# A change to a kernel

A Trainium2 kernel in raw Bass. Each change is traced through the code before it is run; then its result is given, and at the end why.

## The inputs

The reference program's inputs, by name, type and shape:

~~~text
x: float32 [2048, 256]
adj: float32 [2048, 2048]
L0_gnn_W1: float32 [256, 256]
L0_gnn_b1: float32 [256]
L0_gnn_W3: float32 [256, 256]
L0_gnn_b3: float32 [256]
L0_gnn_Wf: float32 [256, 256]
L0_gnn_bf: float32 [256]
L0_ffn_gate_w: float32 [256, 8]
L0_ffn_W1: float32 [8, 256, 1024]
L0_ffn_W2: float32 [8, 1024, 256]
L0_ffn_W3: float32 [8, 256, 1024]
~~~

## The kernel

This version passes the check below. Parts that the changes do not touch are left out, as marked.

~~~python
import concourse.bass as bass
from concourse import mybir
from concourse.alu_op_type import AluOpType as ALU
from contextlib import ExitStack
F32 = mybir.dt.float32
F32R = mybir.dt.float32r
BF16 = mybir.dt.bfloat16
I32 = mybir.dt.int32
U32 = mybir.dt.uint32
ACT = mybir.ActivationFunctionType
AX = mybir.AxisListType
def gnn_and_routed_ffn(nc, x, adj, W1, b1, W3, b3, Wf, bf, gate_w, EW1, EW2, EW3, out):
    P = nc.NUM_PARTITIONS
    N, D = x.shape
    E, _, H = EW1.shape
    KD = D // P
    KH = H // P
    NT = N // P
    CT = 4
    NC = NT // CT
    CW = CT * P
    TOPK = 2
    TILES = (TOPK * N + E * (P - 1)) // P
    EPS = 1e-5
    HW = 512
    RING = 3
    YR = 3
# ... lines 28 to 33 stand in the diff
            return ctx.enter_context(nc.semaphore(name))
        KB = 1024
        arena = ctx.enter_context(nc.sbuf_tensor("arena", [P, 202 * KB // 4], F32))
        base = 16512
        def at(name, shape, dtype, kb):
            return nc.alloc_sbuf_tensor_at(name, shape, dtype, offset=base + int(kb * KB))
# ... lines 40 to 42 left out
        z2 = at("z2", [P, NT - CT, D], F32, 160)
        W1s = at("W1s", [P, 2, KD, D], F32R, 172)
        aT = at("aT", [P, 2, KD, CW], F32R, 176)
        x_res = at("x_res", [P, CT, D], F32, 160)
# ... lines 47 to 54 stand in the diff
        hT = at("hT", [P, 2, KD, CW], F32, 176)
        hTs = at("hTs", [P, 2, KD, CW], F32R, 176)
        hTf = at("hTf", [P, 2, KD, CW], F32, 176)
# ... lines 58 to 64 stand in the diff
        ew = at("ew", [P, 2 * EWS], F32R, 24)
        xg = at("xg", [P, TILES, D], F32, 120)
        heT = at("heT", [P, 2, KH, P], F32R, 160)
        he = at("he", [P, H], F32, 168)
# ... lines 69 to 72 left out
        def sb(name, shape, dt):
            return ctx.enter_context(nc.sbuf_tensor(name, shape, dt))
        ident = sb("ident", [P, P], F32)
        iota = sb("iota", [P, P], F32)
# ... lines 77 to 83 left out
        pcol = sb("pcol", [P, 1], F32)
        idx = sb("idx", [P, TILES], I32)
        wt = sb("wt", [P, TILES], F32)
        idx_st = sb("idx_st", [P, YR, 1], I32)
        used = [0]
        def cut(*shape):
            n = 1
            for s in shape:
                n *= s
            v = route[:, used[0]:used[0] + n]
            used[0] += n
            if len(shape) == 1:
                return v
            names = " ".join("abcd"[:len(shape)])
            return v.rearrange(f"p ({names}) -> p {names}", **dict(zip("abcd", shape)))
# ... lines 99 to 103 left out
        ix8 = cut(CT, E).bitcast(U32)
        oh = cut(2, CT, E)
        ohpos = cut(2, CT, E)
        idxf = cut(2, CT)
# ... lines 108 to 142 stand in the diff
        sel_p = bank[1][:, 0:TILES]
# ... lines 144 to 155 stand in the diff
        xe_p = bank[7]
        s_const = sem("s_const")
        s_zero = sem("s_zero")
        s_x = [sem(f"s_x_in{g}") for g in range(NC)]
# ... lines 160 to 171 left out
        s_a = sem("s_aT_hi")
# ... lines 173 to 179 left out
        s_lo = sem("s_ring_lo")
        s_adjT = sem("s_adjT")
        s_mm = sem("s_adj_products")
# ... lines 183 to 196 left out
        s_bf = sem("s_bf_parts")
        s_dlt = sem("s_gap")
        s_idxf = sem("s_choices")
# ... lines 200 to 212 stand in the diff
        s_slots = sem("s_slots")
        s_raw = [sem(f"s_raw{i}") for i in range(3)]
        s_ew = sem("s_expert_w")
        s_xg = [sem(f"s_xg{i}") for i in range(YR)]
# ... lines 217 to 225 left out
        s_helo = sem("s_heT_lo")
        s_yp = sem("s_y_psum")
# ... lines 228 to 236 stand in the diff
            return isinstance(v, int)
        def expert_load(sp, e, n):
# ... lines 239 to 241 left out
            sp.dma_start(w_raw[:, n, :].rearrange("p (k d) -> p k d", k=k), one).then_inc(s_raw[n], 16)
        def ew_part(buf, n, lo):
            o = buf * EWS
            if n == 2:
                return ew[:, o + 8 * H + 2 * H * lo:o + 8 * H + 2 * H * (lo + 1)]
            v = ew[:, o + 4 * H * lo:o + 4 * H * (lo + 1)].rearrange("p (k d) -> p k d", k=KD)
            return v[:, :, n * H:(n + 1) * H]
        def raw_part(n):
            raw = w_raw[:, n, :]
            return raw if n == 2 else raw.rearrange("p (k d) -> p k d", k=KD)
# ... lines 252 to 257 stand in the diff
                with engine.If(fill == buf + 1):
                    third(e + 1, buf, n)
        @block.sync
        def _(sp):
            xv = x.rearrange("(t p) d -> p t d", p=P)
            adj_rows = adj.rearrange("(t p) n -> t p n", p=P)
            def x_load(g):
                sp.dma_start(x_in[:, CT * g:CT * (g + 1), :], xv[:, CT * g:CT * (g + 1), :]).then_inc(s_x[g], 16)
            def weight_load(i, w, done):
                sp.dma_start(Wg[:, i, :, :], w.rearrange("(k p) d -> p k d", p=P)).then_inc(done, 16)
            x_load(0)
            weight_load(0, W1, s_w1)
            for t in range(NT):
                if t >= 2:
                    sp.wait_ge(s_adj[t % 2], 16 * (t // 2))
                if CT <= t < CT + NC - 1:
                    x_load(t - CT + 1)
                if t == CT + NC:
# ... lines 276 to 280 left out
                    for i in range(2):
                        sp.dma_start(bf_in[i:i + 1, :], bf.rearrange("(o d) -> o d", o=1)).then_inc(s_w, 16)
                    sp.dma_start(gw[:, :, :], gate_w.rearrange("(k p) e -> p k e", p=P)).then_inc(s_w, 16)
                if t == NT - 2:
                    sp.wait_ge(s_zlo, NT)
                sp.dma_start(adj_s[:, t, :], adj_rows[t, :, :]).then_inc(s_adj[t % 2], 16)
            def residual(c):
                sp.dma_start(x_res[:, :, :], xv[:, CT * c:CT * (c + 1), :]).then_inc(s_xres, 16)
            sp.wait_ge(s_zlo, NT + CT)
# ... lines 290 to 292 left out
            for c in range(NC):
                sp.wait_ge(s_x1, CT * (c + 1))
                sp.dma_start(ov[:, CT * c:CT * (c + 1), :], x1[:, :, :]).then_inc(s_x1st, 16)
                sp.wait_ge(s_xn1, CT * (c + 1))
                sp.dma_start(tv[:, CT * c:CT * (c + 1), :], xn1[:, :, :]).then_inc(s_xn1st, 16)
                if c + 1 < NC:
                    sp.wait_ge(s_xn1st, 16 * (c + 1))
                    sp.wait_ge(s_xtp, CT * (c + 1))
                    residual(c + 1)
                if c == 0:
                    for n in range(3):
                        expert_load(sp, 0, n)
                if c == NC - 2:
# ... lines 306 to 311 stand in the diff
                    expert_load(sp, e, n)
        @block.gpsimd
        def _(pool):
            own = [0]
            def settle(ins):
                own[0] += 1
                ins.then_inc(s_pool, 1)
                pool.wait_ge(s_pool, own[0])
            settle(nc.gpsimd.memset(ident[:, :], 0.0))
            nc.gpsimd.affine_select(out=ident[:, :], in_=ident[:, :], compare_op=ALU.not_equal, fill=1.0, base=0,
                                    pattern=[[-1, P]], channel_multiplier=1).then_inc(s_const, 1)
            nc.gpsimd.memset(zero_rows[:, :], 0.0).then_inc(s_const, 1)
            settle(nc.gpsimd.memset(ones_b[:, :], 1.0))
            settle(nc.gpsimd.affine_select(out=tri[:, :], in_=ones_b[:, :], compare_op=ALU.is_gt, fill=0.0, base=0,
                                           pattern=[[1, P]], channel_multiplier=-1))
            nc.gpsimd.iota(iota[:, :], pattern=[[1, P]], base=0, channel_multiplier=0,
# ... lines 328 to 334 stand in the diff
            settle(nc.gpsimd.affine_select(out=eq_q[:, :], in_=eq_q[:, :], compare_op=ALU.is_ge, fill=0.0, base=0,
                                           pattern=[[-NT, E]], channel_multiplier=1))
            settle(nc.gpsimd.affine_select(out=eq_q[:, :], in_=eq_q[:, :], compare_op=ALU.is_ge, fill=0.0,
                                           base=NT - 1, pattern=[[NT, E]], channel_multiplier=-1)
                   )
            settle(nc.gpsimd.tensor_copy(kq[:, :], pcol[:, :]))
            for e in range(1, E):
                m = nc.gpsimd.tensor_scalar(wt[:, 0:1], pcol[:, :], float(NT * e), float(-NT), ALU.is_ge, ALU.mult)
                settle(m)
                last = nc.gpsimd.tensor_tensor(kq[:, :], kq[:, :], wt[:, 0:1], ALU.add)
# ... lines 345 to 364 stand in the diff
            pool.wait_ge(s_x1st, 16 * NC)
            for j in range(TILES):
                if j >= YR:
                    pool.wait_ge(s_xg[j % YR], 16 * (j // YR))
                nc.gpsimd.indirect_dma_start(
                    out=xg[:, j, :], out_offset=None, in_=table[:, :],
                    in_offset=bass.IndirectOffsetOnAxis(ap=idx[:, j:j + 1], axis=0),
                    bounds_check=N + P - 1).then_inc(s_xg[j % YR], 16)
            def wait_now(which, value):
                pool.wait_ge(which, value)
                pool.sem_inc(s_alone, 1)
            def add_rows(j, u):
                wait_now(s_y, j + 1)
                if not (static(j) and j == 0):
                    wait_now(s_sc, 16 * j)
                nc.gpsimd.indirect_dma_start(
                    out=out[:, :], out_offset=bass.IndirectOffsetOnAxis(ap=idx_st[:, u, :], axis=0),
                    in_=y_st[:, u, :], in_offset=None, bounds_check=N + P - 1,
                    compute_op=ALU.add).then_inc(s_sc, 16)
            for u in range(YR):
                add_rows(u, u)
            pool.wait_ge(s_te, 1)
            total = nc.gpsimd.value_load(te_i[0:1, TILES + 1:TILES + 2], min_val=E, max_val=TILES)
            with nc.gpsimd.Fori(1, TILES // YR) as i:
                for u in range(YR):
                    j = i * YR + u
                    with nc.gpsimd.If(total > j):
                        add_rows(j, u)
            for u in range(YR):
                pool.wait_ge(s_xg[u], 16 * (TILES // YR))
            pool.wait_ge(s_sc, 16 * total)
        @block.scalar
        def _(act):
# ... lines 398 to 400 left out
            def x_hi(g):
                act.wait_ge(s_xn, g + 1)
                nc.scalar.copy(Z[:, 0, CT * g:CT * (g + 1), :], x_in[:, CT * g:CT * (g + 1), :]).then_inc(s_zhi, CT)
            def hi_of_block(s):
                layer, c, jb = s // S1, s % S1 // NT, s % NT
                blk = adj_s[:, CT * c:CT * (c + 1), jb * P:(jb + 1) * P]
                dst = ring[:, s % RING, 0, :].rearrange("p (i n) -> p i n", i=CT)
                if s >= RING:
                    act.wait_ge(s_mm, s - RING + 1)
                if layer == 0:
                    act.wait_ge(s_tp, s + 1)
                    src = tp[s % 2][:, :].rearrange("p (i n) -> p i n", i=CT)
                    nc.scalar.copy(dst, src).then_inc(s_hi, 1)
                    nc.scalar.copy(blk, src).then_inc(s_adjT, 1)
                else:
                    nc.scalar.copy(dst, blk).then_inc(s_hi, 1)
            def a_hi(c, f):
                act.wait_ge(s_mm, NT * (c + 1))
                if c == 0:
                    act.wait_ge(s_zero, 32)
                    act.wait_ge(s_bf, 1)
                else:
                    act.wait_ge(s_z2p, CT * c)
                nc.scalar.copy(aT[:, 0, f, :], acc[c % 2][f][:, :]).then_inc(s_a, 1)
            def hidden1(c, f):
                act.wait_ge(s_hp, KD * (c + 1))
                for out_f in (hTs[:, 0, f, :], hTf[:, 1, f, :]):
                    last = nc.scalar.activation(out_f, sm[f][:, :], ACT.Relu, bias=bT[:, 0, f:f + 1])
                last.then_inc(s_h1, 1)
            def hidden2(c):
                act.wait_ge(s_mm, S1 + NT * (c + 1))
# ... lines 432 to 439 left out
            def z_hi(t):
                if t >= NT - CT:
                    act.wait_ge(s_z2p, t + 1)
                    act.wait_ge(s_mm, S1)
                    nc.scalar.copy(Z[:, 0, t, :], sm[t % 2][:, 0:D]).then_inc(s_zhi, 1)
                    return
                act.wait_ge(s_z2, t + 1)
                act.wait_ge(s_mm, S1 - NT + t + 1)
                nc.scalar.copy(Z[:, 0, t, :], z2[:, t, :]).then_inc(s_zhi, 1)
            def token_work(c, k):
# ... lines 450 to 457 left out
                if k in (10, 11):
                    for i in (2 * k - 20, 2 * k - 19):
                        act.wait_ge(s_xtp, CT * c + i + 1)
                        nc.scalar.copy(xT[:, i, :, :],
                                       token_bank(c, i)[:, 0:D].rearrange("p (k n) -> p k n", k=KD)).then_inc(s_xt, 1)
# ... lines 463 to 476 stand in the diff
                layer, c, jb = s // S1, s % S1 // NT, s % NT
                if s == S1:
                    act.wait_ge(s_adjT, S1)
# ... lines 480 to 483 left out
                    x_hi(1 + s // CT)
                if s == CT:
# ... lines 486 to 491 stand in the diff
                    hidden1(s // NT - 1, jb - 4)
                if jb == 1 and s > S1 + NT:
                    hidden2(c - 1)
                if layer == 0 and c == NC - 1 and 2 <= jb < NT - CT + 2:
                    z_hi(jb - 2)
                if layer == 1 and c == 0 and jb in (8, 9):
                    z_hi(NT - CT + 2 * jb - 16)
                    z_hi(NT - CT + 2 * jb - 15)
                if layer == 1 and c >= 2:
# ... lines 501 to 506 stand in the diff
                token_work(NC - 1, k)
            act.wait_ge(s_exp, NC)
            nc.scalar.activation(dlt[:, :], ex[:, :], ACT.Silu).then_inc(s_alone, 1)
            def xe_hi(j):
# ... lines 511 to 513 left out
                nc.scalar.copy(xeT[:, 0, :, :], xe_p[:, 0:D].rearrange("p (k n) -> p k n", k=KD)).then_inc(s_xehi, 1)
            def y_out(j, u):
                act.wait_ge(s_yp, j + 1)
                if not static(j) or j >= YR:
                    act.wait_ge(s_sc, 16 * (j - YR + 1))
                nc.scalar.copy(idx_st[:, u, :], idx[:, bass.ds(j, 1)])
                nc.scalar.activation(y_st[:, u, :], y_p[:, 0:D], ACT.Copy,
                                     scale=wt[:, bass.ds(j, 1)]).then_inc(s_y, 1)
            def third_hi(e, buf, n):
                act.wait_ge(s_raw[n], 16 * (e + 1))
                nc.scalar.copy(ew_part(buf, n, 0), raw_part(n)).then_inc(s_whi, 1)
            def tile(j, u, plan=None):
# ... lines 526 to 531 stand in the diff
                    nc.scalar.activation(sil[:, h, :], up_p[h][:, :], ACT.Silu).then_inc(s_sil, 1)
                if not (static(j) and j == TILES - 1):
                    xe_hi(j + 1)
                if not (static(j) and j == 0):
# ... lines 536 to 540 left out
            def guarded(j, u):
                with nc.scalar.If(total > j):
                    plan = plan_of(nc.scalar, j)
                    tile(j, u, plan)
                    refill(nc.scalar, plan, 2, third_hi)
                    act.sem_inc(s_alone, 1)
                with nc.scalar.If(total == j):
                    y_out(j - 1, (u - 1) % YR)
# ... lines 549 to 555 stand in the diff
                refill(nc.scalar, plan, 2, third_hi)
            total = nc.scalar.value_load(te_i[0:1, TILES + 1:TILES + 2], min_val=E, max_val=TILES)
            with act.Fori(1, TILES // YR) as i:
# ... lines 559 to 563 left out
        def _(dve):
            own = [0]
            def settle(ins):
                own[0] += 1
                ins.then_inc(s_dve, 1)
                dve.wait_ge(s_dve, own[0])
# ... lines 570 to 573 left out
            def spread():
# ... lines 575 to 577 left out
                nc.vector.tensor_scalar(mv[:, :, 1], mv[:, :, 1], EPS, None, ALU.add).then_inc(s_var, 1)
# ... lines 579 to 581 left out
            def x_norm(g, part):
# ... lines 583 to 594 left out
                if part == 3:
                    dve.wait_ge(s_zhi, CT * (g + 1))
                    tiles = slice(CT * g, CT * (g + 1))
                    nc.vector.tensor_tensor(Z[:, 1, tiles, :], x_in[:, tiles, :], Z[:, 0, tiles, :].bitcast(F32),
                                            ALU.subtract).then_inc(s_zlo, CT)
            def lo_of_block(s):
                layer, c, jb = s // S1, s % S1 // NT, s % NT
# ... lines 602 to 606 left out
                lo = ring[:, s % RING, 1, :].rearrange("p (i n) -> p i n", i=CT)
                src = adj_s[:, CT * c:CT * (c + 1), jb * P:(jb + 1) * P]
                nc.vector.tensor_tensor(lo, src, hi, ALU.subtract).then_inc(s_lo, 1)
            def z_lo(t):
                dve.wait_ge(s_zhi, NT + t + 1)
                src = sm[t % 2][:, 0:D] if t >= NT - CT else z2[:, t, :]
                nc.vector.tensor_tensor(Z[:, 1, t, :], src, Z[:, 0, t, :].bitcast(F32),
                                        ALU.subtract).then_inc(s_zlo, 1)
            def a_lo(c, f):
                dve.wait_ge(s_a, KD * c + f + 1)
                nc.vector.tensor_tensor(aT[:, 1, f, :], acc[c % 2][f][:, :], aT[:, 0, f, :].bitcast(F32),
                                        ALU.subtract).then_inc(s_alo, 1)
            def h_lo(c):
                dve.wait_ge(s_h1, KD * (c + 1))
                nc.vector.tensor_tensor(hTs[:, 1, :, :], hTf[:, 1, :, :], hTs[:, 0, :, :].bitcast(F32),
                                        ALU.subtract).then_inc(s_hlo, 1)
# ... lines 623 to 632 left out
            def tile_counts(n):
                tq = tmp_j[:, 0:2 * E].rearrange("p (a e) -> p a e", a=2)
                if n == 0:
                    dve.wait_ge(s_cnt, 1)
                    mark(nc.vector.tensor_scalar(cnt_i[:, :], cnt_p, float(P - 1), None, ALU.add))
                    mark(nc.vector.memset(end[:, :], 1.0))
                if n == 1:
                    marked()
                    mark(nc.vector.tensor_scalar(cnt_i[:, :], cnt_i[:, :], P.bit_length() - 1, None,
                                                 ALU.logical_shift_right))
                if n == 2:
                    marked()
                    settle(nc.vector.tensor_copy(cnt[:, :], cnt_i[:, :]))
                    mark(nc.vector.tensor_scalar(tl[:, 1, :], cnt[:, :], 1.0, None, ALU.max))
                if n == 3:
                    marked()
                    settle(nc.vector.tensor_tensor_scan(cnt[:, :], end[:, :], tl[:, 1, :], 0.0, ALU.mult, ALU.add))
                    mark(nc.vector.tensor_copy(end[:, :], cnt[:, :]))
                if n == 4:
                    marked()
                    settle(nc.vector.tensor_tensor(tl[:, 0, :], end[:, :], tl[:, 1, :], ALU.subtract))
                    for a in range(2):
                        mark(nc.vector.tensor_tensor(tq[:, a, :], tl[:, a, :], eq_q[:, :], ALU.mult))
                if n == 5:
                    marked()
                    mark(nc.vector.tensor_reduce(sq[:, :], tq, AX.X, ALU.add))
                if n == 6:
                    marked()
                    mark(nc.vector.tensor_scalar(sq[:, 0:1], sq[:, 0:1], kq[:, :], 1.0, ALU.add, ALU.add))
                    mark(nc.vector.tensor_tensor(sq[:, 1:2], kq[:, :], sq[:, 1:2], ALU.is_lt))
# ... lines 663 to 686 stand in the diff
                    dve.wait_ge(s_th, CT * c + i + 1)
                    dve.wait_ge(s_xres, 16 * (c + 1))
                    nc.vector.tensor_tensor(x1[:, i, :], x1[:, i, :], x_res[:, i, :], ALU.add).then_inc(s_x1, 1)
# ... lines 690 to 697 left out
                if k in (8, 9):
                    for i in (2 * k - 16, 2 * k - 15):
                        nc.vector.tensor_scalar(xn1[:, i, :], x1[:, i, :], mv[:, i, 0:1], rstd[:, i:i + 1],
                                                ALU.subtract, ALU.mult).then_inc(s_xn1, 1)
                if k == NT - 2:
# ... lines 703 to 710 left out
                    nc.vector.tensor_tensor(dlt[:, :], m8[:, :, 1], m8[:, :, 0], ALU.subtract).then_inc(s_dlt, 1)
                    nc.vector.tensor_copy(idxf[:, :, :], ix8[:, :, 0:2].rearrange("p i k -> p k i")).then_inc(s_idxf, 1)
# ... lines 713 to 726 left out
                if k == SLOTS[c]:
                    dve.wait_ge(s_pos, c + 1)
                    for k2 in range(2):
                        last = nc.vector.tensor_tensor(ohpos[:, k2, :, :], oh[:, k2, :, :],
                                                       pos_p.rearrange("p (i e) -> p i e", e=E), ALU.mult)
# ... lines 732 to 756 stand in the diff
                nc.vector.tensor_scalar(one_rows[:, :], iota[0:2, :], 0.0, 1.0, ALU.mult, ALU.add)
                nc.vector.tensor_scalar(sign, pcol[0:2, :], -2.0, 1.0, ALU.mult, ALU.add)
                settle(nc.vector.tensor_copy(bf_hi[:, :], bf_in[:, :]))
# ... lines 760 to 765 stand in the diff
                if part == 0:
                    dve.wait_ge(s_w1, 16)
                    settle(nc.vector.tensor_copy(W1s[:, 0, :, :], Wg[:, 0, :, :]))
                    nc.vector.tensor_tensor(W1s[:, 1, :, :], Wg[:, 0, :, :], W1s[:, 0, :, :].bitcast(F32),
                                            ALU.subtract).then_inc(s_w1s, 1)
            x_norm(1, 0)
            for s in range(2 * S1):
                layer, c, jb = s // S1, s % S1 // NT, s % NT
                if s == S1:
                    dve.wait_ge(s_adjT, S1)
# ... lines 776 to 778 left out
                if s == NT - 5:
                    dve.wait_ge(s_const, 4)
                    split_bf()
                if s == NT - 3:
                    settle(nc.vector.tensor_copy(W3s[:, 0, :, :], Wg[:, 1, :, :]))
                    nc.vector.tensor_tensor(W3s[:, 1, :, :], Wg[:, 1, :, :], W3s[:, 0, :, :].bitcast(F32),
                                            ALU.subtract).then_inc(s_w3s, 1)
                if NT <= s < S1 + NT:
                    before = s // NT - 1
                    if jb in (1, 2):
                        a_lo(before, jb - 1)
                    if jb == 6:
                        h_lo(before)
                    if jb in (8, 9):
                        for t in (CT * before + 2 * jb - 16, CT * before + 2 * jb - 15):
                            if t < NT - CT:
                                z2_out(t)
                            else:
                                z_lo(t)
                if layer == 0 and c == NC - 1 and 2 <= jb < NT - CT + 2:
                    z_lo(jb - 2)
                if layer == 1 and c >= 2:
# ... lines 801 to 818 stand in the diff
            cmp = tmp_j[0:1, 16:16 + TU * (E - 1)].rearrange("p (j e) -> p j e", e=E - 1)
            te, use, fill, wk_t = (tmp_j[0:1, 700 + TU * a:700 + TU * (a + 1)] for a in range(4))
# ... lines 821 to 842 left out
            def row_copy(j, u, i):
# ... lines 844 to 846 left out
                nc.vector.tensor_copy(xs[:, :], xg[:, bass.ds(j, 1), :].rearrange("p o d -> p (o d)")).then_inc(s_xs, 1)
            def xe_lo(j):
                dve.wait_ge(s_xehi, j + 1)
# ... lines 850 to 856 stand in the diff
                if not (static(j) and j == TILES - 1):
# ... lines 858 to 863 stand in the diff
                        dve.wait_ge(s_hep, 2 * j)
                    nc.vector.tensor_tensor(he[:, h * HW:(h + 1) * HW], sil[:, h, :], up_p[2 + h][:, :],
                                            ALU.mult).then_inc(s_he, 1)
                if not (static(j) and j == TILES - 1):
# ... lines 868 to 873 stand in the diff
                                            heT_p[h][:, :].rearrange("p (k n) -> p k n", k=CT),
                                            heT[:, 0, CT * h:CT * (h + 1), :].bitcast(F32),
                                            ALU.subtract).then_inc(s_helo, 1)
            def guarded(j, u, i):
                with nc.vector.If(total > j):
                    plan = plan_of(nc.vector, j)
                    tile(j, u, i, plan)
                    refill(nc.vector, plan, 2, third_lo)
                    dve.sem_inc(s_alone, 1)
            dve.wait_ge(s_te, 1)
# ... lines 884 to 890 stand in the diff
                refill(nc.vector, plan, 2, third_lo)
            total = nc.vector.value_load(te_i[0:1, TILES + 1:TILES + 2], min_val=E, max_val=TILES)
            with dve.Fori(1, TILES // YR - 1) as i:
# ... lines 894 to 898 left out
        def _(pe):
            pe.wait_ge(s_const, 3)
# ... lines 901 to 912 left out
            def product(s):
                n, jb = s // NT, s % NT
                pe.wait_ge(s_lo, s + 1)
# ... lines 916 to 919 left out
                if jb == 0 and n >= 2:
                    if n - 2 < NC:
                        pe.wait_ge(s_alo, KD * (n - 1))
                    else:
                        pe.wait_ge(s_h2, n - 1 - NC)
                    if n >= NC + 2:
                        pe.wait_ge(s_xt, CT * (n - NC - 1))
                hi, lo = ring[:, s % RING, 0, :], ring[:, s % RING, 1, :]
# ... lines 928 to 934 left out
                last.then_inc(s_mm, 1)
# ... lines 936 to 946 left out
            def z2_rows(t):
# ... lines 948 to 954 left out
                for k in range(KD):
                    for hl, wl in ((0, 0), (0, 1), (1, 0)):
                        last = nc.tensor.matmul(sm[t % 2][:, 0:D], hTs[:, hl, k, (t % CT) * P:(t % CT + 1) * P],
# ... lines 958 to 970 stand in the diff
                        b = token_bank(c, i)[:, 0:D]
                        pe.wait_ge(s_h2, c + 1)
# ... lines 973 to 987 left out
                if k in (11, 12):
                    for i in (2 * k - 22, 2 * k - 21):
                        pe.wait_ge(s_xt, CT * c + i + 1)
                        if c >= 1:
                            pe.wait_ge(s_qs, c)
# ... lines 993 to 996 left out
                if k == NT:
# ... lines 998 to 1006 stand in the diff
                layer, c, jb = s // S1, s % S1 // NT, s % NT
# ... lines 1008 to 1021 left out
            for k in range(NT + 1):
                token_work(NC - 2, NT + k)
                token_work(NC - 1, k)
            nc.tensor.matmul(cnt_p, ones_b[:, :], m_bf[:, 2, 0:E], start=True, stop=True).then_inc(s_cnt, 1)
# ... lines 1026 to 1034 stand in the diff
                    pe.wait_ge(s_xelo, j)
                for k in range(KD):
# ... lines 1037 to 1053 left out
            def down_from(buf):
                o = buf * EWS + 8 * H
                three(y_p[:, 0:D], 0, KH, heT, lambda k, lo: ew[:, o + 2 * H * lo + D * k:][:, 0:D]).then_inc(s_yp, 1)
            def up(j, e):
                pe.wait_ge(s_ew, 3 * e + 2)
# ... lines 1059 to 1063 left out
            def down(j, e):
                pe.wait_ge(s_ew, 3 * e + 3)
# ... lines 1066 to 1085 left out
            def middle(j, plan, last=False):
# ... lines 1087 to 1090 left out
                with nc.tensor.If(following[2] == 1):
                    up(j + 1, following[0])
                    if last:
                        pe.wait_ge(s_xelo, TILES)
# ... lines 1095 to 1098 left out
            pe.wait_ge(s_ew, 2)
# ... lines 1100 to 1114 left out
            with nc.tensor.If(plan_of(nc.tensor, TILES)[2] == 2):
                down(TILES - 1, E - 1)
                pe.wait_ge(s_he, 2 * TILES)
# ... lines 1118 to 1134 left out
~~~

## The check

Each version is built for the chip and then run in the instruction-level simulator with its race detector on. The run must end, and the outputs must be finite and agree with the reference within bounds. A version can fail by a data race, a semaphore race, a deadlock, NaN or inf, wrong values, a read of memory that it has not written, or a refusal by the build. The simulator fills memory that was never written with NaN and refuses most reads of bytes that still belong to an earlier tile.

## Change 1, to the kernel above

~~~diff
--- before.py
+++ after.py
@@ -28,6 +28,7 @@
     TURN = 6
     assert TILES % YR == 0 and (TILES - 3) % TURN == 0 and NT * E == P and KD == 2
     table = nc.dram_tensor("ffn_in_rows", (N + P, D), F32).ap()
+    slots = nc.dram_tensor("slot_rows", (E * N, 2), F32).ap()
     ctx = ExitStack()
     with ctx:
         def sem(name):
@@ -47,8 +48,6 @@
         x1 = at("x1", [P, CT, D], F32, 164)
         xn1 = x_res
         xT = at("xT", [P, CT, KD, P], F32, 168)
-        oh_q = at("oh_q", [P, 2, P], F32R, 172)
-        oh_s = at("oh_s", [P, 2, 3 * P], F32R, 173)
         zero_rows = at("zero_rows", [P, D], F32, 176)
         bf_in = at("bf_in", [2, D], F32, 177)
         bf_hi = at("bf_hi", [2, D], F32R, 178)
@@ -58,7 +57,6 @@
         ring = at("ring", [P, RING, 2, CW], F32R, 184)
         Wg = at("Wg", [P, 3, KD, D], F32, 196)
         W3s = at("W3s", [P, 2, KD, D], F32R, 196)
-        oh_m = at("oh_m", [P, 2, P], F32, 198)
         route = at("route", [P, KB // 2], F32, 196)
         w_raw = at("w_raw", [P, 3, 2 * H], F32, 0)
         EWS = 12 * H
@@ -108,35 +106,27 @@
         dlt = cut(CT)
         ex = cut(CT)
         wk = cut(2, CT)
-        gsl = cut(2 * CT).bitcast(I32)
-        qi = cut(2 * CT).bitcast(I32)
-        si = cut(2 * CT).bitcast(I32)
-        qf = cut(2 * CT)
-        sf = cut(2 * CT)
+        gsl = cut(NC, 2 * CT).bitcast(I32)
         posk = cut(2, CT)
         cnt = cut(E)
         cnt_i = cut(E).bitcast(I32)
         tl = cut(2, E)
         end = cut(E)
         sq = cut(2)
-        vcol = sb("vcol", [P, NT], F32)
+        val = sb("val", [P, NC, 2 * CT, 2], F32)
         eq_q = sb("eq_q", [P, E], F32)
         kq = sb("kq", [P, 1], F32)
         bf_sign = sb("bf_sign", [2, 1], F32)
         m_bf = sb("m_bf", [P, 3, CT * E], BF16)
-        whi2 = sb("whi2", [P, 2, 2, 2 * CT], F32R)
-        info = at("info", [P, 2, P], F32, 184)
+        info = at("info", [P, P, 2], F32, 184)
         sel = at("sel", [P, P], F32, 185)
         tmp_j = at("tmp_j", [P, 8 * P], F32, 186)
-        oh_q2 = at("oh_q2", [P, 2, P], F32R, 190)
-        oh_s2 = at("oh_s2", [P, 2, 3 * P], F32R, 191)
-        oh_m2 = at("oh_m2", [P, 2, P], F32, 194)
+        no_rows = at("no_rows", [P, P, 2], F32, 179)
         te_i = sb("te_i", [1, TILES + 2], I32)
         bank = [ctx.enter_context(nc.psum_tensor(f"bank{i}", [P, HW], F32)) for i in range(8)]
         acc = [[bank[0], bank[1]], [bank[2], bank[3]]]
         tp = [bank[4], bank[5]]
         sm = [bank[6], bank[7]]
-        info_p = bank[5]
         gate_p = bank[4][:, 0:CT * E]
         pos_p = bank[4][:, CT * E:2 * CT * E]
         cnt_p = bank[0][:, 0:E]
@@ -144,12 +134,6 @@
         wt_p = bank[2][:, 0:TILES]
         def token_bank(c, i):
             return (sm + acc[c % 2])[i]
-        def oh_slot(c, n):
-            m = 2 * CT * c + n
-            four = c >= NC - 2
-            used = m - 1 if not four or (c == NC - 2 and n < 2) else m - 3
-            q, mask, s3 = (oh_q, oh_m, oh_s) if not four or n % 4 < 2 else (oh_q2, oh_m2, oh_s2)
-            return q[:, n % 2, :], mask[:, n % 2, :], s3[:, n % 2, :], used
         up_p = bank[0:4]
         heT_p = bank[4:6]
         y_p = bank[6]
@@ -200,13 +184,13 @@
         s_exp = sem("s_exp")
         s_m = sem("s_chosen")
         s_pos = sem("s_pos_psum")
-        s_oh = sem("s_onehots")
-        s_mask = sem("s_slot_mask")
-        s_ohw = sem("s_weighted_onehots")
-        s_inf = sem("s_info_mm")
+        s_none = sem("s_empty_slots")
+        s_scat = sem("s_slots_stored")
+        s_inf = sem("s_slots_loaded")
         s_qs = sem("s_slot_of_choice")
         s_te = sem("s_tile_experts")
         s_whi = sem("s_expert_w_hi")
+        s_whi0 = sem("s_first_expert_w_hi")
         s_cnt = sem("s_counts_psum")
         s_sel = sem("s_select")
         s_selp = sem("s_slots_psum")
@@ -228,9 +212,7 @@
         s_y = sem("s_y")
         s_sc = sem("s_y_added")
         SLOTS = [NT + (10 if c == NC - 2 else 2) for c in range(NC)]
-        HOT = [[NT + k for k in ((12, 12, 12, 12, 16, 16, 16, 16) if c == NC - 2 else (3, 4, 6, 7, 9, 10, 12, 13))]
-               for c in range(NC)]
-        STEPS = HOT[-1][-1] + 2
+        STEPS = NT + 4
         S1 = NC * NT
         block = ctx.enter_context(nc.Block())
         def static(v):
@@ -252,6 +234,13 @@
         def plan_of(engine, j):
             v = engine.value_load(te_i[0:1, bass.ds(j, 1)], min_val=0, max_val=12 * E * E - 1)
             return v % E, v // E % E, v // (E * E) % 4, v // (4 * E * E)
+        def half_of(v, h):
+            if len(v.shape) == 3:
+                return v[:, h, :]
+            return v[:, h * H:(h + 1) * H]
+        def first_expert_at(c, jb):
+            return {(2, 3): (0, 0), (2, 5): (0, 1), (2, 8): (1, 0), (2, 10): (1, 1),
+                    (3, 3): (2, 0), (3, 5): (2, 1)}.get((c, jb))
         def refill(engine, plan, n, third):
             e, _, _, fill = plan
             for buf in range(2):
@@ -306,6 +295,10 @@
                     for n in range(3):
                         sp.wait_ge(s_ew, n + 1)
                         expert_load(sp, 1, n)
+            sp.wait_ge(s_scat, 16 * 2 * NT)
+            sp.wait_ge(s_lo, 2 * S1)
+            sp.wait_ge(s_mm, 2 * S1)
+            sp.dma_start(info[:, :, :], slots.rearrange("(q s) v -> q s v", s=P)).then_inc(s_inf, 16)
             with sp.Fori(2, E) as e:
                 for n in range(3):
                     sp.wait_ge(s_ew, 3 * (e - 1) + n + 1)
@@ -328,7 +321,10 @@
                            allow_small_or_imprecise_dtypes=True)
             nc.gpsimd.iota(pcol[:, :], pattern=[[0, 1]], base=0, channel_multiplier=1,
                            allow_small_or_imprecise_dtypes=True)
-            nc.gpsimd.iota(vcol[:, :], pattern=[[-P, NT]], base=N, channel_multiplier=-1,
+            nc.gpsimd.iota(val[:, :, :, 0].rearrange("p c (k i) -> p c k i", k=2), pattern=[[CW, NC], [0, 2], [P, CT]],
+                           base=0, channel_multiplier=1, allow_small_or_imprecise_dtypes=True)
+            nc.gpsimd.memset(no_rows[:, :, 1], 0.0)
+            nc.gpsimd.iota(no_rows[:, :, 0], pattern=[[1, P]], base=N, channel_multiplier=0,
                            allow_small_or_imprecise_dtypes=True).then_inc(s_const, 1)
             settle(nc.gpsimd.memset(m_run[:, :, :], 0.0))
             settle(nc.gpsimd.memset(eq_q[:, :], 1.0))
@@ -345,20 +341,13 @@
                 if e < E - 1:
                     settle(last)
             last.then_inc(s_const, 1)
-            def split(e, n):
-                pool.wait_ge(s_raw[n], 16 * (e + 1))
-                nc.gpsimd.tensor_scalar(ew_part(e, n, 0), raw_part(n), 1.0, 0.0, ALU.mult, ALU.add).then_inc(s_whi, 1)
-                pool.wait_ge(s_whi, 3 * e + n + 1)
-                nc.gpsimd.tensor_tensor(ew_part(e, n, 1), raw_part(n), ew_part(e, n, 0).bitcast(F32),
-                                        ALU.subtract).then_inc(s_ew, 1)
-            pool.wait_ge(s_lo, S1 + 2 * NT)
-            split(0, 0)
-            split(0, 1)
-            pool.wait_ge(s_lo, S1 + 3 * NT)
-            split(0, 2)
-            pool.wait_ge(s_lo, 2 * S1)
-            for n in range(3):
-                split(1, n)
+            pool.wait_ge(s_none, 16)
+            for c in range(NC):
+                pool.wait_ge(s_qs, c + 1)
+                for n in range(2 * CT):
+                    nc.gpsimd.indirect_dma_start(
+                        out=slots[:, :], out_offset=bass.IndirectOffsetOnAxis(ap=gsl[:, c, n:n + 1], axis=0),
+                        in_=val[:, c, n, :], in_offset=None, bounds_check=E * N - 1).then_inc(s_scat, 16)
             pool.wait_ge(s_slots, 1)
             pool.wait_ge(s_zero, 32)
             pool.wait_ge(s_xn1st, 16 * NC)
@@ -463,14 +452,11 @@
                 if k == NT:
                     act.wait_ge(s_dlt, c + 1)
                     nc.scalar.activation(ex[:, :], dlt[:, :], ACT.Exp).then_inc(s_exp, 1)
-                for n in range(2 * CT):
-                    if k == HOT[c][n] + 1:
-                        _, mask, s3, _ = oh_slot(c, n)
-                        act.wait_ge(s_mask, 2 * CT * c + n + 1)
-                        for a in range(2):
-                            last = nc.scalar.activation(s3[:, (a + 1) * P:(a + 2) * P], mask, ACT.Copy,
-                                                        scale=whi2[:, c % 2, a, n:n + 1].bitcast(F32))
-                        last.then_inc(s_ohw, 1)
+            def first_hi(n, h):
+                if h == 0:
+                    act.wait_ge(s_raw[n], 16)
+                    act.wait_ge(s_lo, S1 + (3 if n == 2 else 2) * NT)
+                nc.scalar.copy(half_of(ew_part(0, n, 0), h), half_of(raw_part(n), h)).then_inc(s_whi0, 1)
             roots(1)
             x_hi(0)
             for s in range(2 * S1):
@@ -486,6 +472,8 @@
                     act.wait_ge(s_const, 2)
                     for rows in (table, out):
                         act.dma_start(rows[N:N + P, :], zero_rows[:, :]).then_inc(s_zero, 16)
+                    act.wait_ge(s_const, 3)
+                    act.dma_start(slots.rearrange("(q s) v -> q s v", s=P), no_rows[:, :, :]).then_inc(s_none, 16)
                 if NT <= s < S1 + NT and jb in (0, 1):
                     a_hi(s // NT - 1, jb)
                 if NT <= s < S1 + NT and jb in (4, 5):
@@ -501,6 +489,8 @@
                     token_work(c - 2, NT + jb)
                 if layer == 1 and c >= 1:
                     token_work(c - 1, jb)
+                if layer == 1 and first_expert_at(c, jb):
+                    first_hi(*first_expert_at(c, jb))
             hidden2(NC - 1)
             for k in range(STEPS):
                 token_work(NC - 2, NT + k)
@@ -526,6 +516,8 @@
                 for h in range(2):
                     if plan:
                         refill(nc.scalar, plan, h, third_hi)
+                    else:
+                        third_hi(1, 1, h)
                     act.wait_ge(s_ab, 2 * j + h + 1)
                     if not (static(j) and j == 0):
                         act.wait_ge(s_he, 2 * j + h - 1)
@@ -549,7 +541,7 @@
             xe_hi(0)
             act.wait_ge(s_te, 1)
             tile(0, 0)
-            act.wait_ge(s_ew, 6)
+            third_hi(1, 1, 2)
             for u in range(1, YR):
                 plan = plan_of(nc.scalar, u)
                 tile(u, u, plan)
@@ -663,24 +655,8 @@
                 if n == 7:
                     marked()
                     settle(nc.vector.tensor_scalar(sq[:, 0:1], sq[:, 0:1], sq[:, 1:2], -1.0, ALU.mult, ALU.add))
-                    settle(nc.vector.tensor_scalar(sel[:, 0:TILES], iota[:, 0:TILES], sq[:, 0:1], None,
-                                                   ALU.is_equal))
-            def one_hot(c, n):
-                m = 2 * CT * c + n
-                t = CT * c + n % CT
-                if n == 0:
-                    dve.wait_ge(s_qs, c + 1)
-                q, mask, s3, mapped = oh_slot(c, n)
-                if c == NC - 2 and n in (2, 3):
-                    dve.wait_ge(s_mm, 2 * S1)
-                elif mapped > 0:
-                    dve.wait_ge(s_inf, mapped)
-                nc.vector.tensor_scalar(q, iota[:, :], qf[:, n:n + 1], None, ALU.is_equal)
-                nc.vector.tensor_scalar(mask, iota[:, :], sf[:, n:n + 1], None, ALU.is_equal).then_inc(s_mask, 1)
-                nc.vector.tensor_scalar(s3[:, 0:P], iota[:, :], sf[:, n:n + 1], vcol[:, t:t + 1],
-                                        ALU.is_equal, ALU.mult).then_inc(s_oh, 1)
-                if c == NC - 1:
-                    tile_counts(n)
+                    nc.vector.tensor_scalar(sel[:, 0:TILES], iota[:, 0:TILES], sq[:, 0:1], None,
+                                            ALU.is_equal).then_inc(s_sel, 1)
             def token_work(c, k):
                 tiles = {4: (0, 1), 5: (2,), 6: (3,)}.get(k, ())
                 for i in tiles:
@@ -732,25 +708,14 @@
                     settle(last)
                     settle(nc.vector.tensor_reduce(posk[:, :, :], ohpos[:, :, :, :], AX.X, ALU.add))
                     dve.wait_ge(s_exp, c + 1)
-                    nc.vector.tensor_scalar(wk[:, 1, :], ex[:, :], 1.0, None, ALU.add)
-                    settle(nc.vector.scalar_tensor_tensor(
-                        out=gsl[:, :], in0=idxf.rearrange("p k i -> p (k i)"), scalar=float(N),
-                        in1=posk.rearrange("p k i -> p (k i)"), op0=ALU.mult, op1=ALU.add))
-                    shift = P.bit_length() - 1
-                    nc.vector.reciprocal(wk[:, 0, :], wk[:, 1, :])
-                    nc.vector.tensor_scalar(qi[:, :], gsl[:, :], shift, None, ALU.logical_shift_right)
-                    settle(nc.vector.tensor_scalar(si[:, :], gsl[:, :], P - 1, None, ALU.bitwise_and))
-                    nc.vector.tensor_tensor(wk[:, 1, :], ex[:, :], wk[:, 0, :], ALU.mult)
-                    nc.vector.tensor_copy(qf[:, :], qi[:, :])
-                    settle(nc.vector.tensor_copy(sf[:, :], si[:, :]))
-                    wkf = wk.rearrange("p k i -> p (k i)")
-                    whi = whi2[:, c % 2, :, :]
-                    settle(nc.vector.tensor_copy(whi[:, 0, :], wkf))
-                    nc.vector.tensor_tensor(whi[:, 1, :], wkf, whi[:, 0, :].bitcast(F32),
-                                            ALU.subtract).then_inc(s_qs, 1)
-                for n in range(2 * CT):
-                    if k == HOT[c][n]:
-                        one_hot(c, n)
+                    settle(nc.vector.tensor_scalar(wk[:, 1, :], ex[:, :], 1.0, None, ALU.add))
+                    nc.vector.scalar_tensor_tensor(
+                        out=gsl[:, c, :], in0=idxf.rearrange("p k i -> p (k i)"), scalar=float(N),
+                        in1=posk.rearrange("p k i -> p (k i)"), op0=ALU.mult, op1=ALU.add)
+                    weight = val[:, c, :, 1].rearrange("p (k i) -> p k i", k=2)
+                    settle(nc.vector.reciprocal(wk[:, 0, :], wk[:, 1, :]))
+                    nc.vector.tensor_copy(weight[:, 0, :], wk[:, 0, :])
+                    nc.vector.tensor_tensor(weight[:, 1, :], ex[:, :], wk[:, 0, :], ALU.mult).then_inc(s_qs, 1)
             def split_bf():
                 dve.wait_ge(s_w, 7 * 16)
                 sign = bf_sign[:, :]
@@ -760,6 +725,12 @@
                 settle(nc.vector.tensor_scalar(bf_hi[:, :], bf_hi[:, :].bitcast(F32), sign, None, ALU.mult))
                 nc.vector.scalar_tensor_tensor(out=bf_parts[:, :], in0=bf_in[:, :], scalar=pcol[0:2, :],
                                                in1=bf_hi[:, :].bitcast(F32), op0=ALU.mult, op1=ALU.add).then_inc(s_bf, 1)
+            def first_lo(n, h):
+                dve.wait_ge(s_whi0, 2 * n + h + 1)
+                lo = nc.vector.tensor_tensor(half_of(ew_part(0, n, 1), h), half_of(raw_part(n), h),
+                                             half_of(ew_part(0, n, 0), h).bitcast(F32), ALU.subtract)
+                if h == 1:
+                    lo.then_inc(s_ew, 1)
             dve.wait_ge(s_const, 3)
             for part in range(4):
                 x_norm(0, part)
@@ -801,18 +772,15 @@
                     token_work(c - 2, NT + jb)
                 if layer == 1 and c >= 1:
                     token_work(c - 1, jb)
+                if layer == 1 and first_expert_at(c, jb):
+                    first_lo(*first_expert_at(c, jb))
             for k in range(STEPS):
                 token_work(NC - 2, NT + k)
                 token_work(NC - 1, k)
-            dve.wait_ge(s_inf, 2 * NT)
-            nc.vector.tensor_copy(info[:, 0, :], info_p[:, 0:P]).then_inc(s_sel, 1)
-            settle(nc.vector.tensor_copy(info[:, 1, :], info_p[:, P:2 * P]))
-            nc.vector.tensor_tensor(info[:, 1, :], info[:, 1, :], info_p[:, 2 * P:3 * P], ALU.add).then_inc(s_sel, 1)
+            for n in range(8):
+                tile_counts(n)
             dve.wait_ge(s_selp, 1)
-            pad = tmp_j[:, 640:640 + TILES]
-            settle(nc.vector.tensor_scalar(pad, sel_p, 0.0, pcol[:, :], ALU.is_equal, ALU.mult))
-            nc.vector.scalar_tensor_tensor(out=idx[:, :], in0=pad, scalar=float(N), in1=sel_p,
-                                           op0=ALU.add, op1=ALU.subtract).then_inc(s_slots, 1)
+            nc.vector.tensor_copy(idx[:, :], sel_p).then_inc(s_slots, 1)
             dve.wait_ge(s_selp, 2)
             nc.vector.tensor_copy(wt[:, :], wt_p)
             TU = TILES + 1
@@ -850,7 +818,7 @@
                 nc.vector.tensor_tensor(xeT[:, 1, :, :], xe_p[:, 0:D].rearrange("p (k n) -> p k n", k=KD),
                                         xeT[:, 0, :, :].bitcast(F32), ALU.subtract).then_inc(s_xelo, 1)
             def third_lo(e, buf, n):
-                dve.wait_ge(s_whi, 3 * e + n + 1)
+                dve.wait_ge(s_whi, 3 * (e - 1) + n + 1)
                 nc.vector.tensor_tensor(ew_part(buf, n, 1), raw_part(n), ew_part(buf, n, 0).bitcast(F32),
                                         ALU.subtract).then_inc(s_ew, 1)
             def tile(j, u, i, plan=None):
@@ -858,6 +826,8 @@
                     row_copy(j + 1, (u + 1) % YR, i + (u + 1) // YR)
                 if plan:
                     refill(nc.vector, plan, 0, third_lo)
+                else:
+                    third_lo(1, 1, 0)
                 for h in range(2):
                     dve.wait_ge(s_sil, 2 * j + h + 1)
                     if not (static(j) and j == 0):
@@ -868,6 +838,8 @@
                     xe_lo(j + 1)
                 if plan:
                     refill(nc.vector, plan, 1, third_lo)
+                else:
+                    third_lo(1, 1, 1)
                 for h in range(2):
                     dve.wait_ge(s_hehi, 2 * j + h + 1)
                     nc.vector.tensor_tensor(heT[:, 1, CT * h:CT * (h + 1), :],
@@ -884,7 +856,7 @@
             row_copy(0, 0, 0)
             xe_lo(0)
             tile(0, 0, 0)
-            dve.wait_ge(s_ew, 6)
+            third_lo(1, 1, 2)
             for u in range(1, YR):
                 plan = plan_of(nc.vector, u)
                 tile(u, u, 0, plan)
@@ -958,13 +930,6 @@
                                                 W3s[:, wl, k, :], start=(k == hl == wl == 0),
                                                 stop=(k == KD - 1 and hl == 1))
                 last.then_inc(s_z2p, 1)
-            def slot_map(c, n):
-                m = 2 * CT * c + n
-                pe.wait_ge(s_oh, m + 1)
-                pe.wait_ge(s_ohw, m + 1)
-                q, _, s3, _ = oh_slot(c, n)
-                nc.tensor.matmul(info_p[:, 0:3 * P], q, s3, start=(m == 0),
-                                 stop=(m == 2 * NT - 1)).then_inc(s_inf, 1)
             def token_work(c, k):
                 if k in (2, 3):
                     for i in (2 * k - 4, 2 * k - 3):
@@ -998,9 +963,6 @@
                     pe.wait_ge(s_m, c + 1)
                     nc.tensor.matmul(pos_p, tri[:, :], m_bf[:, 0, :], start=True, stop=False)
                     nc.tensor.matmul(pos_p, ones_b[:, :], m_bf[:, 1, :], start=False, stop=True).then_inc(s_pos, 1)
-                for n in range(2 * CT):
-                    if k == HOT[c][n] + 1:
-                        slot_map(c, n)
             transpose_block(0)
             transpose_block(1)
             for s in range(2 * S1):
@@ -1026,9 +988,10 @@
             for k in range(NT + 1, STEPS):
                 token_work(NC - 2, NT + k)
                 token_work(NC - 1, k)
+            pe.wait_ge(s_sel, 1)
+            pe.wait_ge(s_inf, 16)
             for a, b in enumerate((sel_p, wt_p)):
-                pe.wait_ge(s_sel, a + 1)
-                nc.tensor.matmul(b, info[:, a, :], sel[:, 0:TILES], start=True, stop=True).then_inc(s_selp, 1)
+                nc.tensor.matmul(b, info[:, :, a], sel[:, 0:TILES], start=True, stop=True).then_inc(s_selp, 1)
             def rows_T(j):
                 pe.wait_ge(s_xs, j + 1)
                 if not (static(j) and j == 0):
~~~

### Trace

1. The hunks in order.
- DRAM tensor `slots` (E*N, 2) is added.
- `oh_q`, `oh_s`, `oh_m` and their second copies go. `no_rows` [P, P, 2] F32 is placed at 179 KB, and `info` becomes [P, P, 2] at 184.
- `gsl` becomes per chunk (NC, 2*CT). `val` replaces `vcol`. `info_p` and `oh_slot` go.
- Semaphores `s_oh`, `s_mask`, `s_ohw` go. `s_none`, `s_scat`, `s_whi0` come. `s_inf` now counts a load. STEPS becomes NT + 4.
- `half_of` and `first_expert_at` are new.
- SP: loads `info` from `slots` after `s_scat`, `s_lo`, `s_mm`.
- Pool: iotas and a memset fill `val` and `no_rows`; the `split` calls become 32 scatters.
- ACT: `first_hi`, a third DMA at s == CT, and `third_hi(1, 1, h)` in tile 0.
- DVE: `one_hot` goes; the weights go into `val`; `first_lo`, `tile_counts` at the end, and `third_lo(1, 1, n)`.
- PE: `slot_map` goes; the two selecting matmuls read `info[:, :, a]`.

2. Sizes. KD == 2 with P = 128 gives D = 256, and NT*E == P with NC = NT/4. The keys (2, .) and (3, .) of `first_expert_at` fit NC = 4, NT = 16, E = 8. `gsl` takes 4*8 = 32 words of `route`, where the five removed cuts took 40, so `route` does not grow. `val` takes 4*8*2*4 = 256 B. `vcol` (64 B) and `whi2` (128 B) go, so growth is small.

3. Do the scatter counts meet? Pool issues NC * 2*CT = 32 DMAs of 16 each, so `s_scat` ends at 512. SP waits for `16 * 2 * NT` = 512, which is the full total, so shared increments cannot satisfy it early. The question closes there.

4. Is `val` complete before a scatter? Column 0 is written by Pool's iota, and later `settle` calls on Pool follow it. Column 1 is written by DVE, whose last `tensor_tensor` into `weight[:, 1, :]` carries `s_qs`. `gsl[:, c, :]` is written earlier on that same strict-FIFO engine. Pool waits `s_qs, c + 1`. `gsl` is per chunk, so chunk c+1 does not overwrite indices still being read. This closes on `pool.wait_ge(s_qs, c + 1)`.

5. DRAM order on `slots`. The fill DMA raises `s_none` to 16; Pool waits for that before the first scatter, and SP loads only after all scatters. Fill, scatter and load are ordered. Empty slots hold N + s with weight 0, matching the table's spare rows N..N+P-1, so `idx` can be the plain copy of `sel_p`.

6. `s_const`. The increments are the identity, `zero_rows`, the `no_rows` iota (replacing the `vcol` iota) and the last `kq` add, which is 4 as before. ACT waits 3 before reading `no_rows`. The memset of column 1 is issued before that iota. Each Q7 core works through its own 16 partitions in order, and the Trainium skill says completion needs all eight cores, so the iota's increment covers the memset.

7. Who else uses the bytes of `no_rows`? It is P*2*4 = 1024 B per partition at 179 KB, so it covers 179 to 180 KB. Of the printed neighbours, `zero_rows` at 176 (1 KB), `bf_in` at 177 and `bf_hi` at 178, each 1 KB, do not reach 179. The address of `bf_parts` is left out. `aT` at 176 is [P, 2, KD, CW] F32R = 2*2*512*4 = 8 KB, covering 176 to 184. `aT[:, 0, 0, :]` is 176 to 178 and `aT[:, 0, 1, :]` is 178 to 180. The second one contains all of `no_rows`.

8. Is the read of `no_rows` finished before `aT` is written? The read is `act.dma_start(slots.rearrange(...), no_rows[:, :, :]).then_inc(s_none, 16)`, issued under `if s == CT:`, that is s = 4. The write is `a_hi(0, 1)`, at s = NT + 1 = 17, by `nc.scalar.copy(aT[:, 0, f, :], acc[c % 2][f][:, :])`. Its waits for c == 0 are `s_mm` >= 16, `s_zero` >= 32 and `s_bf` >= 1. `s_zero` covers only the two `zero_rows` stores issued earlier on that queue. `s_bf` comes from DVE's `split_bf`, which needs `s_w` and `s_const` >= 4. None of them includes `s_none`.

9. Could an order come through another engine? The only printed wait on `s_none` is `pool.wait_ge(s_none, 16)`, placed after the fourth `s_const` increment. After that, Pool waits for `s_qs`, which is raised in layer 1, far later than s = 17. So nothing Pool does after it can feed `s_mm` = 16 or `s_bf` = 1. Could issue on ACT's own queue give the order? The DMA is asynchronous; the Trainium skill's DMA page says the ordering available is the completion semaphore, and that completion is not FIFO per issuing engine. The earlier stores' `s_zero` count therefore says nothing of the later fill. Left-out ACT lines in `roots` or `token_work` cannot be checked, but `a_hi` itself is printed in full. The write of 179 to 180 KB by ACT is unordered with the fill's read: a write-after-read race, present in every schedule whatever the timing.

10. The expert-0 split. `first_hi` raises `s_whi0` six times; `first_lo(n, h)` waits 2n + h + 1, with maximum 6, in the same order (0,0) to (2,1). `s_ew` rises on h == 1, giving 3. SP at c == NC - 2 waits `s_ew` 1..3 after `residual(c + 1)` has been issued, and DVE reaches (3, 5) without needing the next stores. No cycle shows.

11. Expert 1. `third_hi(1, 1, n)` waits `s_raw[n]` >= 32, filled by `expert_load(sp, 1, n)`. `third_lo` waits `s_whi` >= 3*(1-1) + n + 1 = n + 1, and `s_whi` now starts at expert 1, so the offset agrees.

12. `info` and the ring. `info` at 184 overlays `ring`; SP waits `s_lo` and `s_mm` at 2*S1 first. `tile_counts(0)` waits `s_cnt`, raised by PE after all products, which protects `tmp_j` and `sel`. PE waits `s_sel` 1 and `s_inf` 16 before the matmuls. The strided operand has its partitions in dim 0 and is legal. These places close.

13. Weighing. The counts, DRAM order and split of the weights hold. The one fault found is step 8: the fill DMA reads `no_rows` inside `aT[:, 0, 1, :]`, and `a_hi` waits on `s_zero` and `s_bf` but not on `s_none`. It arises at s = 17 in the first layer, before all the other new paths. A race detector is expected to report it as a data race between the DMA's read and ACT's write, even if the DMA would in practice be done by then.

Verdict before the run: it fails with a data race (chance of passing: 8 in 100).

### Result

The version failed with a data race.

~~~text
RaceCondition: Single-core race (core 0)
WRITE(aT_54) without proper synchronization with prior op READ(no_rows_80) that updates s_empty_slots to 16, but this WRITE only waited on s_empty_slots >= 0. The prior op is SDMA packets on HWDGE queue of Activation (qActDynamicHW) engines 0,1,2,3,4,5,6,7,8,9,10,11,12,13,14,15 (#2 on engine 0).
Prior Instruction I-630 : ACT DMACopy wait:S[s_const]>=3 out=[dt.float32@slot_rows_set:[[256, 128], [1, 256]]] in=[dt.float32@no_rows_80_set:[[256, 128], [1, 256]]] queue=qActDynamicHW mode=Copy oob_is_err=True cce_op=AluOpType.bypass single_packet=False ant_dge_precooked=True  update:S[s_empty_slots]+=16
Current Instruction I-698 : ACT TensorCopy wait:S[s_bf_parts]>=1 out=[dt.float32r@aT_54_set+512:[[2048, 128], [1, 512]]] in=[dt.float32@bank1_set:[[512, 128], [1, 512]]]  update:S[s_aT_hi]++1
~~~

## Trying a fix

Step 8 of the trace found this fault: I-630 is the fill DMA that reads `no_rows` and raises `s_empty_slots` (`s_none`) to 16, and I-698 is `a_hi(0, 1)`, whose ACT copy from bank1 writes `aT` having waited on `s_none` only for 0. The repair must add that wait before the copy.

~~~diff
--- before.py
+++ after.py
@@ -408,4 +408,5 @@
                 if c == 0:
                     act.wait_ge(s_zero, 32)
+                    act.wait_ge(s_none, 16)
                     act.wait_ge(s_bf, 1)
                 else:
~~~

The fill is the only DMA that raises `s_none`, so 16 means all of it has finished, reads included, before either half of `aT` is written. It was issued at s = 4 and needs only `s_const` at 3, so the wait at s = 16 closes no cycle. The risk is a second fault behind the first: the 32 scatters into `slots`, the `info` load over `ring`, or a left-out user of the reused bytes. The printed waits cover these, so passing is more likely than not. Chance of passing: 72 in 100.

The patched version passed the check.

The run confirms the cause: with the one wait added the race is gone and nothing behind it showed; the patched version was not run on a chip. The patch cures the fault. It also makes `a_hi(0, 0)` wait, although its slice, 176 to 178, does not touch `no_rows`. The forecast's "The printed waits cover these" is too wide: no printed wait can be said to cover a left-out user.

## Why change 1 failed

The deciding rule rests on the Trainium skill's DMA page, where the ordering a kernel author has is the completion semaphore: an engine's write can be ordered after a DMA's read by a wait for that DMA's completion, made by the engine itself or reached through another engine, but not by the order of issue on one queue. Before the change the printed tenants of 176 to 179 KB were covered: `s_zero` counted the stores that read `zero_rows`, and `s_bf` followed the reads of `bf_in` and `bf_hi`.

A chip is exposed too: a late read would store other values into empty slots, though 13 blocks lie between (not run).

The trace in hindsight. The verdict before the run was right. Step 8, with the byte ranges of step 7 and the search for another order in step 9, decided it.

Step 13 says the fault comes "before all the other new paths"; in fact Pool's new `val` iota, the `no_rows` memset and iota, and the fill DMA itself come earlier.

Step 7 left the address of `bf_parts` open and step 9 left `roots` and `token_work` open; the message settles that no hidden wait orders the pair, but it says nothing of the address of `bf_parts`, which stays open. The patched version adds one wait and leaves the scatter and `first_hi` paths as they were, so its pass bears out the counts of steps 3 and 10 as far as one run of the check can.

To carry over. When a new DMA source is placed in bytes that a later buffer reuses, check that the first engine write that reaches those bytes is ordered after this DMA's completion, for example by a wait on its semaphore or by a chain that rests on such a wait; an earlier DMA's count on the same queue does not cover it.
